# A change to a kernel

A Trainium2 kernel in raw Bass. Each change is traced through the code before it is run; then its result is given, and at the end why.

## The inputs

The reference program's inputs, by name, type and shape:

~~~text
L0_attn_x: float32 [8, 512, 128]
L0_attn_wq_w: float32 [128, 128]
L0_attn_wq_b: float32 [128]
L0_attn_wk_w: float32 [128, 128]
L0_attn_wk_b: float32 [128]
L0_attn_wv_w: float32 [128, 128]
L0_attn_wv_b: float32 [128]
L0_ffn_w1_w: float32 [512, 128]
L0_ffn_w1_s: float32 [512]
L0_ffn_w2_w: float32 [512, 128]
L0_ffn_w2_s: float32 [512]
L0_ffn_h1_w: float32 [512, 512]
L0_ffn_h1_s: float32 [512]
L0_ffn_h2_w: float32 [512, 512]
L0_ffn_h2_s: float32 [512]
L0_ffn_w3_w: float32 [128, 512]
L0_ffn_w3_s: float32 [128]
L1_attn_Wq: float32 [128, 128]
L1_attn_Wk: float32 [128, 128]
L1_attn_Wv: float32 [128, 128]
L1_attn_Wo: float32 [128, 128]
L1_ffn_w_gate: float32 [352, 128]
L1_ffn_w_up: float32 [352, 128]
L1_ffn_w_down: float32 [128, 352]
L2_attn_norm_w: float32 [128]
L2_attn_Wq: float32 [128, 128]
L2_attn_bq: float32 [128]
L2_attn_Wk: float32 [128, 128]
L2_attn_bk: float32 [128]
L2_attn_Wv: float32 [128, 128]
L2_attn_bv: float32 [128]
L2_attn_Wo: float32 [128, 128]
L2_attn_bo: float32 [128]
L2_ffn_wqkv: float32 [2, 128, 1536]
L2_ffn_q_scale: float32 [2, 64]
L2_ffn_k_scale: float32 [2, 64]
L2_ffn_wo: float32 [2, 512, 128]
L2_ffn_ln_g: float32 [2, 128]
L2_ffn_ln_b: float32 [2, 128]
L2_ffn_w1: float32 [2, 128, 682]
L2_ffn_b1: float32 [2, 682]
L2_ffn_w2: float32 [2, 341, 128]
L2_ffn_b2: float32 [2, 128]
L3_attn_Wk: float32 [32, 128]
L3_attn_Wv: float32 [32, 128]
L3_attn_Wq: float32 [32, 128]
L3_attn_Wo: float32 [128, 32]
L3_attn_ckw: float32 [32, 4]
L3_attn_ckb: float32 [32]
L3_attn_cvw: float32 [32, 4]
L3_attn_cvb: float32 [32]
L3_attn_cqw: float32 [32, 4]
L3_attn_cqb: float32 [32]
L3_attn_mW1: float32 [32, 32]
L3_attn_mW2: float32 [32, 32]
L3_attn_aW: float32 [32, 128]
L3_attn_ab: float32 [32]
L3_attn_eW: float32 [32, 128]
L3_attn_eb: float32 [32]
L3_attn_tW: float32 [32, 128]
L3_attn_tb: float32 [32]
L3_attn_norm_g: float32 [128]
L3_attn_gW: float32 [128, 128]
L3_attn_gb: float32 [128]
L3_ffn_w12: float32 [8, 512, 128]
L3_ffn_w3: float32 [8, 128, 256]
L3_ffn_gate_w: float32 [8, 128]
~~~

## The kernel

This version passes the check below. Parts that the changes do not touch are left out, as marked.

~~~python
from contextlib import ExitStack
import numpy as np
import concourse.bass as bass
from concourse import mybir
F32 = mybir.dt.float32
BF16 = mybir.dt.bfloat16
U32 = mybir.dt.uint32
ALU = mybir.AluOpType
ACT = mybir.ActivationFunctionType
AX = mybir.AxisListType
P = 128
BATCH, T, D = 8, 512, 128
NT = T // P
H, HD = 16, 8
NG = H // 4
EPS_LN = 1e-5
NEG = -1.0e30
HID0 = 512
I1, BLK = 352, 16
INNER, LH, LD, WIN, HID2 = 512, 8, 64, 64, 341
DM, CH = 32, 64
# ... lines 22 to 28 stand in the diff
    def tick(self, ins):
        self.n += 1
        ins.then_inc(self.sem, 1)
    def wait(self):
        if self.n:
            self.eng.wait_ge(self.sem, self.n)
    def do(self, ins):
        self.tick(ins)
        self.wait()
class Kit:
    def __init__(self, nc, ctx):
        self.nc = nc
        self.pool = [ctx.enter_context(nc.semaphore(f"sig{i}")) for i in range(POOL)]
        self.saved = ctx.enter_context(nc.semaphore("parts_saved"))
        self.spread = [ctx.enter_context(nc.semaphore(f"quad_spread{g}")) for g in range(NG)]
        self.factor_stored = ctx.enter_context(nc.semaphore("factor_stored"))
        self.late_landed = ctx.enter_context(nc.semaphore("late_landed"))
        first = self.pool[0].num
        assert [s.num for s in self.pool + [self.saved] + self.spread + [self.factor_stored]] == list(
            range(first, first + POOL + NG + 2))
    def clear(self, spread=False):
        first = self.pool[0].num
        self.nc.vector.sem_clear(range(first, first + (POOL + NG + 2 if spread else POOL)))
        self.nc.all_engine_barrier()
NAMED = {}
def sbuf(nc, ctx, name, shape, dt=F32):
    NAMED[name] = NAMED.get(name, 0) + 1
    if NAMED[name] > 1:
        name = f"{name}_{NAMED[name]}"
    return ctx.enter_context(nc.sbuf_tensor(name, shape, dt))
def keep_busy(nc, K, bank, n):
    for _ in range(n):
        nc.tensor.matmul(K.ps[:, bank, :], K.identb[:, :], K.filler[:, :], start=True, stop=True)
def fp4_blocks(nc, ch, V, Q, a, acc, sc, rs, npart, n):
    nb = n // BLK
    v = V.rearrange("p (b k) -> p b k", k=BLK)
    q = Q.rearrange("p (b k) -> p b k", k=BLK)
    A = a[0:npart, 0:n]
    C = acc[0:npart, 0:n]
    s, r = sc[0:npart, 0:nb], rs[0:npart, 0:nb]
    ch.do(nc.vector.tensor_reduce(s, v, AX.X, ALU.max, apply_absolute_value=True))
    yield
    ch.do(nc.vector.tensor_scalar(s, s, 1.0 / 6.0, 1e-12, ALU.mult, ALU.max))
    yield
    ch.do(nc.vector.reciprocal(r, s))
    yield
    ch.do(nc.vector.tensor_tensor(A.rearrange("p (b k) -> p b k", k=BLK), v,
                                  r.unsqueeze(2).to_broadcast([npart, nb, BLK]), ALU.mult))
    yield
    ch.do(nc.vector.scalar_tensor_tensor(A, A, -1.0, A, ALU.mult, ALU.max))
    yield
    ch.do(nc.vector.tensor_scalar(C, A, 5.0, 2.0, ALU.is_gt, ALU.mult))
    yield
    ch.do(nc.vector.scalar_tensor_tensor(C, A, 3.5, C, ALU.is_gt, ALU.add))
    yield
    ch.do(nc.vector.scalar_tensor_tensor(C, A, 2.5, C, ALU.is_gt, ALU.add))
    yield
    ch.do(nc.vector.tensor_scalar(C, C, 2.0, None, ALU.mult))
    yield
    for mid in (1.75, 1.25, 0.75, 0.25):
        ch.do(nc.vector.scalar_tensor_tensor(C, A, mid, C, ALU.is_gt, ALU.add))
        yield
    ch.do(nc.vector.tensor_scalar(A, V, 0.0, 2.0, ALU.is_ge, ALU.mult))
    yield
    ch.do(nc.vector.scalar_tensor_tensor(A, A, 1.0, C, ALU.subtract, ALU.mult))
    yield
    ch.do(nc.vector.tensor_scalar(s, s, 0.5, None, ALU.mult))
    yield
    ch.do(nc.vector.tensor_tensor(q, A.rearrange("p (b k) -> p b k", k=BLK),
                                  s.unsqueeze(2).to_broadcast([npart, nb, BLK]), ALU.mult))
    yield
def quantize_weights(nc, K, w, q, scr, ch, quantized):
    values = w[:, :, :].rearrange("p c d -> p (c d)")
    for _ in fp4_blocks(nc, ch, values, q[:, :, :].rearrange("p c d -> p (c d)"), *scr, P, 9 * D):
        pass
    nc.vector.engine_nop().then_inc(quantized, 1)
def weight_turns(K, q):
    turns = []
    for m in range(2):
        for c in range(3):
# ... lines 109 to 119 left out
def gated_layer_norm(nc, K):
    silu_done, vec, var_ready, rstd_ready, xn_ready, turned, evac = K.pool[0:7]
    with nc.Block() as block:
# ... lines 123 to 146 left out
        def _(pe):
            keep_busy(nc, K, 3, 18)
            for t in range(NT):
                pe.wait_ge(xn_ready, t + 1)
                nc.tensor.transpose(K.ps[:, 0, t * P:(t + 1) * P], K.xn[:, t, :], K.ident[:, :]).then_inc(turned, 1)
# ... lines 152 to 158 left out
def prepare(nc, K, layer, beside=None, then=None):
# ... lines 160 to 166 left out
    with ExitStack() as tmp:
# ... lines 168 to 172 left out
        with nc.Block() as block:
# ... lines 174 to 269 left out
            def _(pe):
                keep_busy(nc, K, 3, 13)
                for t in range(NT):
                    pe.wait_ge(xn_ready, t + 1)
                    nc.tensor.transpose(K.ps[:, 6, t * P:(t + 1) * P], K.xn[:, t, :], K.ident[:, :]).then_inc(turned, 1)
                if rms:
                    keep_busy(nc, K, 3, 9)
                    for t in range(NT):
                        pe.wait_ge(xr_ready, t + 1)
                        nc.tensor.transpose(K.ps[:, 7, t * P:(t + 1) * P], K.xr[:, t, :],
                                            K.ident[:, :]).then_inc(xr_turned, 1)
# ... lines 281 to 283 left out
                if rope:
# ... lines 285 to 289 left out
                    for m in range(2):
                        for t in range(NT):
                            mm = nc.tensor.transpose(K.ps[:, 4 + m, t * P:(t + 1) * P], qk[:, t, m * D:(m + 1) * D],
                                                     K.ident[:, :])
# ... lines 294 to 371 left out
def attention(nc, K, causal, wo=None, bo=None, combine=True, beside=None, after_store=False):
    (scored, reduced, turned, hi_ready, lo_ready, masked, rows, scored2, exped, weighed, oT_ready, oturned, vec,
# ... lines 374 to 403 left out
    with ExitStack() as tmp:
# ... lines 405 to 409 left out
        with nc.Block() as block:
            @block.tensor
            def _(pe):
# ... lines 413 to 444 left out
                for s in range(STEPS):
                    first, maxima, second, weigh, back = at_step(s)
                    for g in maxima:
                        pe.wait_ge(reduced, PER * (g + 1))
                        bank_read("maxima", g)
                        for t in range(NT):
                            mm = nc.tensor.transpose(K.ps[0:4, bank("maxima", g), t * P:(t + 1) * P],
                                                     nmax[:, t, 4 * g:4 * g + 4], K.ident[:, :])
                        mm.then_inc(turned, 1)
                    for g in back:
                        pe.wait_ge(oT_ready, g + 1)
                        for t in range(NT):
                            mm = nc.tensor.transpose(K.ps[:, 5, t * P:(t + 1) * P], oT[:, g % 2, t * P:(t + 1) * P],
                                                     K.ident[:, :])
# ... lines 459 to 468 left out
                    for q in weigh:
# ... lines 470 to 481 left out
                        mm.then_inc(weighed, 1)
                    beside.run(beside.on_tensor, s)
                beside.run(beside.on_tensor)
                if wo is not None:
                    pe.wait_ge(att_ready, NG)
                    for t in range(NT):
                        mm = nc.tensor.transpose(K.ps[:, 0, t * P:(t + 1) * P], K.att[:, t, :], K.ident[:, :])
# ... lines 489 to 496 left out
            def _(act):
                for s in range(-beside.BEFORE, STEPS):
# ... lines 499 to 505 left out
                    for m in second:
                        k = m % 16 // 4
                        q = m // 4
                        if q >= QUADS:
                            act.wait_ge(weighed, q - QUADS + 1)
# ... lines 511 to 514 left out
                    for q in weigh:
                        g, k = divmod(q, NT)
                        if k == NT - 1:
                            act.wait_ge(weighed, q + 1)
# ... lines 519 to 599 left out
        K.clear(spread=True)
# ... lines 601 to 603 left out
        self.nc, self.K = nc, K
# ... lines 605 to 614 left out
        nc, K = self.nc, self.K
# ... lines 616 to 645 left out
        nc, K = self.nc, self.K
# ... lines 647 to 664 left out
        nc, K = self.nc, self.K
# ... lines 666 to 674 left out
class Fp4Ffn(Beside):
# ... lines 676 to 682 left out
        self.nc, self.K = nc, K
# ... lines 684 to 690 left out
    def tensor(self, pe):
        nc, K = self.nc, self.K
        yield self.XQ_STEP
        pe.wait_ge(self.xq_ready, 1)
        for t in range(NT):
            mm = nc.tensor.transpose(K.ps[:, 7, t * P:(t + 1) * P], self.xq[:, t, :], K.ident[:, :])
# ... lines 697 to 707 left out
        for c in range(3):
# ... lines 709 to 714 left out
            for t in range(NT):
                mm = nc.tensor.transpose(K.ps[0:n, 6 + c % 2, t * P:(t + 1) * P], self.h[:, t, c * P:c * P + n],
                                         K.ident[:, :])
# ... lines 718 to 728 left out
        nc, K = self.nc, self.K
# ... lines 730 to 746 left out
        nc, K = self.nc, self.K
# ... lines 748 to 777 left out
def local_qkv(nc, K, ctx, L):
# ... lines 779 to 790 left out
    def tensor(pe, banks_free=None):
        for t in range(NT):
            mm = nc.tensor.transpose(K.ps[:, 7, t * P:(t + 1) * P], (K.y if L else K.xn)[:, t, :],
                                     K.ident[:, :])
# ... lines 795 to 809 left out
        def turn(t):
            for m in range(2):
# ... lines 812 to 814 left out
                for p in range(LH // 2):
                    mm = nc.tensor.transpose(K.ps[:, 6 + m, p * P:(p + 1) * P],
                                             qk[:, t % 2, m, p * P:(p + 1) * P], K.ident[:, :])
# ... lines 818 to 898 left out
def local_attention(nc, K, L):
    (scored, lowered, exped, zeroed, summed, inverted, scaled, turned, copied, kept, weighed, oT_ready,
# ... lines 901 to 903 left out
    with ExitStack() as tmp:
# ... lines 905 to 909 left out
        with nc.Block() as block:
            @block.tensor
            def _(pe):
# ... lines 913 to 929 left out
                def turn(w):
# ... lines 931 to 935 left out
                    for e in range(2):
                        if w:
                            pe.wait_ge((copied, kept)[e], w)
                        for i in range(2):
                            t = 2 * u + i
                            for k in range(max(t - 1, 0), t + 1):
                                o = (k + t - first) * P
                                mm = nc.tensor.transpose(K.ps[:, 4 + e, o:o + P],
                                                         probs[:, w % RING, e, i, (k - t + 1) * P:(k - t + 2) * P],
                                                         K.ident[:, :])
                        mm.then_inc(turned, 1)
                def weigh(p):
# ... lines 948 to 959 left out
                    mm.then_inc(weighed, 1)
# ... lines 961 to 980 left out
            def _(dve):
# ... lines 982 to 995 left out
                def copy(w):
# ... lines 997 to 999 left out
                    if p >= 2 and u == 0:
                        dve.wait_ge(weighed, p - 1)
# ... lines 1002 to 1016 left out
            def _(act):
# ... lines 1018 to 1028 left out
                def copy(w):
# ... lines 1030 to 1032 left out
                    if p >= 2 and u == 0:
                        act.wait_ge(weighed, p - 1)
                    nc.scalar.activation(pT[:, p % 2, 1, first * P:(first + n) * P], K.ps[:, 5, 0:n * P],
                                         ACT.Identity).then_inc(kept, 1)
                def output(p):
                    act.wait_ge(weighed, p + 1)
# ... lines 1039 to 1058 left out
class Glu(Beside):
# ... lines 1060 to 1062 left out
        self.nc, self.K, self.L = nc, K, L
# ... lines 1064 to 1073 left out
    def tensor(self, pe):
        nc, K, L = self.nc, self.K, self.L
        for t in range(NT):
            mm = nc.tensor.transpose(K.ps[:, self.y_bank, t * P:(t + 1) * P], K.y[:, t, :], K.ident[:, :])
# ... lines 1078 to 1080 left out
        for t in range(NT):
            mm = nc.tensor.transpose(K.ps[:, self.back_bank, t * P:(t + 1) * P], K.shT[:, t * P:(t + 1) * P],
                                     K.ident[:, :])
# ... lines 1084 to 1087 left out
        for t in range(NT):
            mm = nc.tensor.transpose(K.ps[:, self.turn_bank, t * P:(t + 1) * P], self.hn[:, t, :], K.ident[:, :])
# ... lines 1090 to 1113 left out
        nc, K, L = self.nc, self.K, self.L
# ... lines 1115 to 1144 left out
        nc, K = self.nc, self.K
# ... lines 1146 to 1150 left out
        nc, K, L = self.nc, self.K, self.L
# ... lines 1152 to 1165 left out
    K.v_tm = sbuf(nc, ctx, "v_tm", [P, NT, INNER])
    K.qT = sbuf(nc, ctx, "qT", [P, LH // 2, T])
    K.kT = sbuf(nc, ctx, "kT", [P, LH // 2, T])
    K.oT = sbuf(nc, ctx, "oT2", [P, LH // 2, T])
# ... lines 1170 to 1189 left out
def experts(nc, K, b, next_x):
    (gated, vec, e_in, e_done, h12, silu_done, hid_ready, out_done, used, top_read, projected, gate_projected,
     raw_ready, conv_ready, sig_done, abs_ready, exp_done, ln_done, aet_ready, y_ready, y_done, f_ready,
     stored, loaded) = K.pool[0:24]
    th = slice(64, 96)
    with ExitStack() as tmp:
# ... lines 1196 to 1210 left out
        fac = K.att
        with nc.Block() as block:
# ... lines 1213 to 1251 left out
            def _(act):
                act.wait_ge(e_in, 1)
                nc.scalar.activation(ex[:, :], ex[:, :], ACT.Exp).then_inc(e_done, 1)
                for n in range(2 * E3):
# ... lines 1256 to 1258 left out
                    if n == 5:
                        nc.scalar.activation(aet[0:64, :], K.ps[0:64, 5, :], ACT.Sigmoid,
# ... lines 1261 to 1272 left out
                nc.scalar.activation(K.y[:, :, :], K.y[:, :, :], ACT.Silu).then_inc(y_done, 1)
            @block.vector
            def _(dve):
# ... lines 1276 to 1313 left out
                def memory_part(e):
# ... lines 1315 to 1331 left out
                    if e == 4:
                        dve.wait_ge(gate_projected, 1)
                        ch.do(nc.vector.tensor_tensor(fac[:, :, :], K.ps[:, 6, :].rearrange("p (t d) -> p t d", t=NT),
                                                      K.g3_b[:, :].unsqueeze(1).to_broadcast([P, NT, D]), ALU.add))
                        ch.do(nc.vector.tensor_tensor(fac[:, :, :], fac[:, :, :],
# ... lines 1337 to 1354 left out
                dve.wait_ge(y_done, 1)
                nc.vector.tensor_tensor(fac[:, :, :], fac[:, :, :], K.y[:, :, :], ALU.mult).then_inc(f_ready, 1)
            @block.sync
            def _(sp):
                sp.dma_start(K.x_d[b, :, :].rearrange("(t p) d -> p t d", p=P), K.x[:, :, :]).then_inc(stored, 16)
                sp.wait_ge(stored, 16)
                sp.dma_start(K.x[:, :, :], next_x).then_inc(loaded, 16)
                sp.wait_ge(conv_ready, 1)
                sp.dma_start(K.kvq_d[b, :, :], conv[:, :]).then_inc(stored, 16)
                sp.wait_ge(sig_done, 1)
                sp.wait_ge(aet_ready, 1)
                sp.dma_start(K.aet_d[b, :, :], aet[:, :]).then_inc(stored, 16)
                sp.wait_ge(f_ready, 1)
                sp.dma_start(K.fac_d[b, :, :].rearrange("(t p) d -> p t d", p=P), fac[:, :, :]).then_inc(
                    K.factor_stored, 16)
                sp.wait_ge(stored, 48)
# ... lines 1371 to 1399 left out
def build_kernel(nc, A, out):
    NAMED.clear()
    with ExitStack() as ctx:
        K = Kit(nc, ctx)
        K.ps = ctx.enter_context(nc.psum_tensor("banks", [P, 8, 512], F32))
        K.x_d = nc.dram_tensor("x_scratch", [BATCH, T, D], F32, kind="Internal").ap()
        K.fac_d = nc.dram_tensor("factor_scratch", [BATCH, T, D], F32, kind="Internal").ap()
        K.parts_d = nc.dram_tensor("parts_scratch", [2, 3, H * HD, T], BF16, kind="Internal").ap()
        K.ones_d = nc.dram_tensor("ones_scratch", [2, H, T], BF16, kind="Internal").ap()
        K.kvq_d = nc.dram_tensor("kvq_scratch", [BATCH, 96, T], F32, kind="Internal").ap()
        K.aet_d = nc.dram_tensor("aet_scratch", [BATCH, 96, T], F32, kind="Internal").ap()
        def sb(name, shape, dt=F32, c=ctx):
            return sbuf(nc, c, name, shape, dt)
        K.ident = sb("ident", [P, P])
        K.neghalf = sb("neghalf", [P, 2 * NT * LH])
        K.stats = sb("stats", [P, NT, 6])
        K.mv = sb("mv", [P, NT, 2])
        K.var = sb("var", [P, NT])
        K.rstd = sb("rstd", [P, NT])
# ... lines 1419 to 1422 left out
def batch_loop(nc, K, ctx, A, out):
# ... lines 1424 to 1436 left out
    K.w0_qkv = whole("w0_qkv", loads=soon)
    K.b0_qkv = whole("b0_qkv", bc=True, loads=soon)
    K.w0_1, K.w0_2, K.w0_h1, K.w0_h2, K.w0_3 = [
        whole(n, loads=soon) for n in ("w0_1", "w0_2", "w0_h1", "w0_h2", "w0_3")]
    K.s0_1, K.s0_2, K.s0_h1, K.s0_h2 = [whole(n, loads=soon) for n in ("s0_1", "s0_2", "s0_h1", "s0_h2")]
    K.s0_3 = whole("s0_3", bc=True, loads=soon)
    K.w1_q, K.w1_k, K.w1_v, K.w1_o = [whole(n) for n in ("w1_q", "w1_k", "w1_v", "w1_o")]
    K.w_gu = sb("w_gu", [P, 2 * I1])
    K.w_down = sb("w_down", [P, 3, D])
    K.w2_q, K.w2_k, K.w2_v, K.w2_ao = [whole(n) for n in ("w2_q", "w2_k", "w2_v", "w2_ao")]
    K.b2_q, K.b2_k = whole("b2_q"), whole("b2_k")
    K.b2_v, K.b2_ao, K.rmsw = [whole(n, bc=True) for n in ("b2_v", "b2_ao", "rmsw")]
    K.w2_qkv, K.w2_o, K.w2_up, K.w2_down, K.b2_up, K.b2_down, K.ln2_g, K.ln2_b = [], [], [], [], [], [], [], []
# ... lines 1450 to 1462 left out
    K.w3_up, K.w3_down, K.w3_gate, K.w3_kvq, K.w3_aet, K.w3_g = [
        whole(n) for n in ("w3_up", "w3_down", "w3_gate", "w3_kvq", "w3_aet", "w3_g")]
    K.g3_b, K.norm3 = whole("g3_b", bc=True), whole("norm3", bc=True)
    K.conv_w, K.conv_b, K.b3_aet = whole("conv_w"), whole("conv_b"), whole("b3_aet")
    cos, sin = rope_tables()
    K.rope_cos = whole("rope_cos", nc.inline_tensor(cos, name="rope_cos_c").ap(), loads=soon)
    K.rope_sin = whole("rope_sin", nc.inline_tensor(sin, name="rope_sin_c").ap(), loads=soon)
    K.iota8 = whole("iota8", nc.inline_tensor(np.arange(E3, dtype=np.float32), name="iota8_c").ap(), bc=True)
    K.cosq, K.sinq, K.cosk, K.sink = [[sb(f"{n}{L}", [P, NT, LD]) for L in range(2)]
                                      for n in ("cosq", "sinq", "cosk", "sink")]
    K.x, K.xn, K.att, K.g = [sb(n, [P, NT, D]) for n in ("x", "xn", "att", "g")]
    K.v32 = sb("v32", [P, NT, H, 32])
    K.xnT = sb("xnT", [P, T])
    K.identb = sb("identb", [P, P], BF16)
    K.filler = sb("filler", [P, T], BF16)
    K.mask_q = sb("mask_q", [P, P], BF16)
    K.mask_k = sb("mask_k", [P, P], BF16)
    K.mask_bands = sb("mask_bands", [P, 3, P + WIN], BF16)
    soon.insert(0, (K.x[:, :, :], x_tiles(0)))
    with ExitStack() as tmp:
# ... lines 1483 to 1494 left out
        first.append((K.ident[:, :], nc.inline_tensor(np.eye(P, dtype=np.float32), name="ident_c").ap()))
# ... lines 1496 to 1498 left out
        K.late_loads = len(late)
        turns = weight_turns(K, q4)
        first_landed, soon_landed, filled, vec, pvec, quantized, turned, copied = K.pool[0:8]
        with nc.Block() as block:
# ... lines 1503 to 1544 left out
            def _(pe):
                pe.wait_ge(quantized, 1)
                for src, n, ps, _ in turns:
                    nc.tensor.transpose(ps, src, K.ident[0:n, 0:n]).then_inc(turned, 1)
        K.clear()
    with nc.Fori(0, BATCH) as b:
# ... lines 1551 to 1555 left out
        with rows():
            with ExitStack() as prep:
                K.parts = sbuf(nc, prep, "parts", [P, 2, 3, T], BF16)
                ffn = TernaryFfn(nc, K, prep).start(nc)
                prepare(nc, K, 0, beside=ffn)
                attention(nc, K, False, beside=ffn, after_store=True)
        with rows():
            with ExitStack() as prep:
                K.parts = sbuf(nc, prep, "parts", [P, 2, 3, T], BF16)
                ffn = Fp4Ffn(nc, K, prep).start(nc)
                prepare(nc, K, 1, beside=ffn)
                attention(nc, K, True, K.w1_o, beside=ffn)
        with ExitStack() as two:
            K.xr, K.y = [sbuf(nc, two, n, [P, NT, D]) for n in ("xr", "y")]
            K.shT = sbuf(nc, two, "shT", [P, T])
            with ExitStack() as prep:
                K.xrT = sbuf(nc, prep, "xrT", [P, T])
                K.parts = sbuf(nc, prep, "parts", [P, 2, 3, T], BF16)
                local_buffers(nc, K, prep)
                with ExitStack() as scratch:
                    prepare(nc, K, 2, then=local_qkv(nc, K, scratch, 0))
                    K.clear()
                local_attention(nc, K, 0)
            with rows() as both:
                attention(nc, K, True, K.w2_ao, K.b2_ao, combine=False, beside=Glu(nc, K, both, 0, False))
            local_sublayer(nc, K, 1)
            with ExitStack() as tmp:
                run_alone(nc, K, Glu(nc, K, tmp, 1, True))
            gated_layer_norm(nc, K)
        with ExitStack() as three:
            K.y = sbuf(nc, three, "y3", [P, NT, D])
            experts(nc, K, b, x_tiles(b + 1))
def memory(nc, K, ctx, A, out):
    def sb(name, shape, dt=F32):
        return sbuf(nc, ctx, name, shape, dt)
    G, J, R = 2, 4, 4
    wo, mw, mean_w, blocks = sb("wo3", [P, J, D]), sb("mw", [P, 3, 32]), sb("mean_w", [96, 3, CH]), sb("blocks", [P, 1, J, CH])
    aet = sb("aet_in", [96, BATCH, T])
    k_in, v_in, q_f = [sb(n, [P, G, T]) for n in ("k_all", "v_all", "q_all")]
    k_f, v_f, nth_s = [sb(n, [P, NCH, P]) for n in ("k", "v", "nth")]
    x = sb("x_back", [P, BATCH, NT, D])
    om_et, Es, C = sb("om_et", [P, 2, J, T]), sb("Es", [P, J, T]), sb("C", [P, J, T])
    om, et = om_et[:, 0, :, :], om_et[:, 1, :, :]
    fac = om_et[:, :, :, :].rearrange("p m j (t d) -> p (m j) t d", d=D)
    om_s, et_s, Ea, imp, A_s, B_s = [
        sb(n, [P, G, T]) for n in ("om_s", "et_s", "E_all", "impulse", "A_all", "B_all")]
    k_t, v_t = [sb(n, [P, NCH, P]) for n in ("k_tok", "v_tok")]
    ksq = sb("k_squares", [P, NCH, P])
    nth_t, k_sum = [sb(n, [P, NCH, J]) for n in ("nth_tok", "k_sum")]
    ident2 = sb("ident2", [P, CH])
    W, S, Wd, Sd, WS = [sb(n, [P, 2, G, 32]) for n in ("W", "S", "W_decayed", "S_decayed", "S_share")]
    W2 = sb("W2", [P, G, 32])
    W1T_bd, W2T_bd = [sb(n, [P, R, G, P]) for n in ("W1T_bd", "W2T_bd")]
    S_bd = sb("S_bd", [P, R, 2, G, P])
    W2_bd = sb("W2_bd", [P, 1, G, P])
    sg_f, sg_t, sg_r, h_t, dp_f, z_sq, hr, hra, hrb, ds, dst = [
        sb(n, [P, P]) for n in ("sg_f", "sg_t", "sg_r", "h_tok", "dp", "dz_sq", "hr", "hr_a", "hr_b",
                                "ds", "ds_part")]
    h_f, hp_sq = sb("h", [P, R, P]), sb("hp_sq", [P, 2, P])
    q_bd, hr_bd = sb("q_bd", [P, G, J, NCH, CH]), sb("hr_bd", [P, G, J, CH])
    qa, qb = sb("q_a", [P, G, T]), sb("q_b", [P, G, T])
    dzp, uw = sb("dz_dp", [P, 2, P]), sb("u_w", [P, R, 2, P])
    ec = sb("ec", [P, 2, J, 2, 32])
    m1, m2 = sb("m1", [P, R, J, CH]), sb("m2", [P, J, CH])
    hp, z_sum, n2, gain, sc = [sb(n, [P, J]) for n in ("hp", "z_sum", "n2", "gain", "sc")]
    hp_sum = sb("hp_sum", [P, 2, J])
    ends = sb("ends", [P, 2, NCH, J])
    keys_s = sb("keys_scaled", [P, 2, P])
    ret = sb("ret", [P, G, T])
    sq, part = v_in, k_in[:, :, :].rearrange("p n (j d) -> p n j d", d=D)
    ss, rstd = sb("out_ss", [P, 2, J]), sb("out_rstd", [P, 2, J])
    mean = np.full((96, 3, CH), 0.0, np.float32)
    for m in range(3):
        mean[32 * m:32 * m + 32, m, :] = 1.0 / 32
    block = np.ascontiguousarray(np.kron(np.eye(J, dtype=np.float32), np.ones((32, CH), np.float32)).reshape(P, 1, J, CH))
    consts = [(blocks[:, :, :, :], nc.inline_tensor(block, name="blocks_c").ap())]
    for j in range(J):
        q = slice(32 * j, 32 * j + 32)
        consts += [(wo[q, j, :], A["w3_o"]), (mw[q, :, :], A["mem_w"])]
    (const_in, kvq_in, x_in, meant, om_ready, et_ready, spread, sp_act, sp_dve, k_turned, v_turned, t_copied, n_turned,
# ... lines 1636 to 1643 stand in the diff
    j32 = lambda t: t.rearrange("p (j d) -> p j d", d=32)
    units = lambda c: {4: [(0, 0)], 5: [(0, 1)], 6: [(1, 0)], 7: [(1, 1)]}.get(c, [])
    out_bank = lambda i: 1 if i in (5, 7) else 7
    order = [(t, g) for t in range(NT) for g in range(G)]
    first_bd = lambda t, n: t[:, n, :, :].rearrange("p g (j n) -> p g j n", n=32)
    diagonal = lambda src: src.unsqueeze(2).to_broadcast([P, G, J, 32])
    mask = blocks[:, :, :, 0:32].to_broadcast([P, G, J, 32])
    with nc.Block() as block:
        @block.sync
        def _(sp):
            sp.wait_ge(K.factor_stored, 16)
    K.clear()
    with nc.Block() as block:
        @block.sync
        def _(sp):
            sp.dma_start(mean_w[:, :, :], nc.inline_tensor(mean, name="mean_c").ap()).then_inc(mean_in, 16)
            for b in (0, 4, 1, 5, 2, 6, 3, 7):
                sp.dma_start(aet[:, b, :], K.aet_d[b, :, :]).then_inc(aet_in[b % 4], 16)
# ... lines 1662 to 1670 stand in the diff
                             x[:, 4 * g:4 * g + 4, t, :]).then_inc(stored, 16)
            sp.wait_ge(stored, 16 * len(order))
        @block.scalar
        def _(act):
            for m, dst_ in enumerate((k_in, v_in, q_f)):
                src = K.kvq_d[:, 32 * m:32 * m + 32, :].rearrange("(g j) p t -> j p g t", j=J)
                for j in range(J):
                    act.dma_start(dst_[32 * j:32 * j + 32, :, :], src[j]).then_inc(q_in if m == 2 else kvq_in, 16)
            act.wait_ge(bd_clear, 2)
            for j in range(J):
# ... lines 1681 to 1686 stand in the diff
                                     bias=1.0).then_inc(om_ready, 1)
            for g in range(G):
                act.wait_ge(spread, 3 * g + 1)
                nc.scalar.activation(om_s[:, g, :], K.ps[:, 3 * g, :], ACT.Identity, scale=-0.1,
                                     bias=1.0).then_inc(sp_act, 1)
                act.wait_ge(spread, 3 * g + 3)
                nc.scalar.activation(nth_s[:, :, g * CH:(g + 1) * CH],
                                     K.ps[:, 3 * g + 2, :].rearrange("p (c t) -> p c t", t=CH), ACT.Identity,
                                     scale=-0.02).then_inc(sp_act, 1)
            for n in range(2):
                act.wait_ge(k_turned, n + 1)
                nc.scalar.activation(k_t[:, 4 * n:4 * n + 4, :], K.ps[:, 6 + n, :].rearrange("p (c d) -> p c d", d=P),
                                     ACT.Identity).then_inc(t_copied, 1)
            for n in range(2):
# ... lines 1701 to 1709 stand in the diff
            def squares(i):
                act.wait_ge(o_done, i + 1)
                nc.scalar.activation(sq[:, i % 2, :], K.ps[:, out_bank(i), :], ACT.Square).then_inc(sq_done, 1)
            def scale(i):
                act.wait_ge(rs_done, i + 1)
                if i >= 2:
                    act.wait_ge(y_done, i - 1)
                for j in range(J):
                    nc.scalar.activation(part[:, i % 2, j, :], K.ps[:, out_bank(i), j * D:(j + 1) * D], ACT.Identity,
                                         scale=rstd[:, i % 2, j:j + 1]).then_inc(part_done, 1)
            def gate(c):
                act.wait_ge(zr_done, c + 1)
                nc.scalar.activation(g2(sg_r[:, :]), K.ps[:, 5:7, 0:CH], ACT.Sigmoid).then_inc(sgr, 1)
            def spread_retrieved(c):
                act.wait_ge(hr_done, c + 1)
                if c:
                    act.wait_ge(g2_done, c)
                else:
                    act.wait_ge(bd_clear, 3)
                for j in range(J):
                    q = slice(32 * j, 32 * j + 32)
                    nc.scalar.activation(hr_bd[q, :, j, :], g2(hr[:, :])[q, :, :], ACT.Identity).then_inc(hbd_done, 1)
            for c in range(NCH):
                act.wait_ge(z_fdone, c + 1)
                nc.scalar.activation(sg_f[:, :], K.ps[:, 0, 0:P], ACT.Sigmoid).then_inc(sgf, 1)
                act.wait_ge(z_tdone, c + 1)
                if c:
                    act.wait_ge(ds_done, c)
                nc.scalar.activation(sg_t[:, :], K.ps[:, 1, 0:P], ACT.Sigmoid).then_inc(sgt, 1)
                if c:
                    act.wait_ge(w2_turned, c)
                    for j in range(J):
                        q = slice(32 * j, 32 * j + 32)
                        nc.scalar.activation(W2_bd[q, 0, :, q], W2[q, :, :], ACT.Identity).then_inc(w3_done, 1)
                act.wait_ge(ht_done, c + 1)
                nc.scalar.activation(hp_sq[:, 0, :], h_t[:, :], ACT.Square).then_inc(h_squared, 1)
                for t, g in units(c - 1):
                    scale(2 * t + g)
                if c >= 2:
                    spread_retrieved(c - 2)
                act.wait_ge(dp_done, 2 * c + 2)
                nc.scalar.activation(hp_sq[:, 1, :], dzp[:, 1, :], ACT.Square).then_inc(p_squared, 1)
                if c:
                    act.wait_ge(s_done, c)
                    for j in range(J):
                        q = slice(32 * j, 32 * j + 32)
                        nc.scalar.activation(S_bd[q, c % R, :, :, q].rearrange("p m g d -> p (m g) d"),
                                             S[q, :, :, :].rearrange("p m g d -> p (m g) d"), ACT.Identity).then_inc(s_bd, 1)
                if c >= 3:
                    keep(c - 3)
                for t, g in units(c):
                    squares(2 * t + g)
                if c >= 1:
                    gate(c - 1)
            scale(3)
            spread_retrieved(NCH - 2)
            keep(NCH - 3)
            gate(NCH - 1)
            for i in (4, 5):
                squares(i)
            spread_retrieved(NCH - 1)
            keep(NCH - 2)
            for i in (4, 5):
                scale(i)
            keep(NCH - 1)
            for i in (6, 7):
                squares(i)
            for i in (6, 7):
                scale(i)
        @block.tensor
        def _(pe):
            pe.wait_ge(mean_in, 16)
            for j in range(J):
                pe.wait_ge(aet_in[j], 32)
                for m in range(2):
                    for g in range(G):
                        mm = nc.tensor.matmul(K.ps[64 * g:64 * g + 64, 2 * j + m, :], mean_w[:, m, :], aet[:, 4 * g + j, :],
                                              start=True, stop=True, tile_position=(0, 64 * g))
                    mm.then_inc(meant, 1)
            for g in range(G):
# ... lines 1790 to 1796 left out
            pe.wait_ge(laid_out, 2)
            pe.wait_ge(om_ready, J)
            pe.wait_ge(et_ready, J)
            for src, turned, used in ((k_f, k_turned, 0), (v_f, v_turned, 2)):
                for c in range(NCH):
                    if used and c % 4 == 0:
                        pe.wait_ge(t_copied, c // 4 + 1)
                    mm = nc.tensor.transpose(K.ps[:, 6 + c // 4, c % 4 * P:(c % 4 + 1) * P], src[:, c, :], K.ident[:, :])
# ... lines 1805 to 1808 left out
            for c in range(NCH):
                mm = nc.tensor.transpose(K.ps[:, 4 + c // 4, c % 4 * P:(c % 4 + 1) * P], nth_s[:, c, :], K.ident[:, :])
            mm.then_inc(n_turned, 1)
            pe.wait_ge(nth_ready, 1)
# ... lines 1813 to 1831 left out
            def first_products(c):
                pe.wait_ge(q_in, 16 * (J + BATCH))
# ... lines 1834 to 1847 left out
            def second_products(c):
                pe.wait_ge(hbd_done, J * (c + 1))
# ... lines 1850 to 1860 left out
            def project(i):
                t, g = order[i]
                pe.wait_ge(kept, 2 * t + 2)
                if i >= 6:
                    pe.wait_ge(part_done, 4 * (i - 1))
                elif i and i != 5:
                    pe.wait_ge(part_done, 4 * i)
# ... lines 1868 to 1881 left out
                pe.wait_ge(h_done, c + 1)
                pe.wait_ge(w2_done, c + 1)
                for g in range(G):
                    mm = nc.tensor.matmul(K.ps[:, 2, g * CH:(g + 1) * CH], W2T_bd[:, c % R, g, :],
                                          h_f[:, c % R, g * CH:(g + 1) * CH], start=True, stop=True)
                mm.then_inc(pf_done, 1)
                pe.wait_ge(ht_done, c + 1)
                for g in range(G):
                    mm = nc.tensor.matmul(K.ps[64 * g:64 * g + 64, 1, 0:P], h_f[:, c % R, g * CH:(g + 1) * CH],
                                          W2T_bd[:, c % R, g, :], start=True, stop=True, tile_position=(0, 64 * g))
                mm.then_inc(pt_done, 1)
                pe.wait_ge(dp_done, 2 * c + 1)
                pe.wait_ge(w3_done, 1 + J * c)
                for g in range(G):
                    mm = nc.tensor.matmul(K.ps[64 * g:64 * g + 64, 0, 0:P], dp_f[:, g * CH:(g + 1) * CH],
                                          W2_bd[:, 0, g, :], start=True, stop=True, tile_position=(0, 64 * g))
                mm.then_inc(dh_done, 1)
                first_products(c)
                if c >= 3:
                    second_retrieval(c - 3)
                for t, g in units(c):
                    project(2 * t + g)
                if c + 1 == NCH:
                    first_retrieval(c - 1)
                    continue
                for m in range(2):
                    pe.wait_ge(ec_done, 2 * c + m + 1)
                    for g in range(G):
                        half = slice(64 * g, 64 * g + 64)
                        for j in range(J):
                            mm = nc.tensor.matmul(K.ps[32 * j:32 * j + 32, 2 + g, m * 64:(m + 1) * 64],
                                                  keys_s[half, m, 32 * j:32 * j + 32],
                                                  ec[half, m, j, :, :].rearrange("p x d -> p (x d)"),
                                                  start=(m == 0), stop=(m == 1),
                                                  tile_position=(64 * g, 32 * j))
                mm.then_inc(upd_done, 1)
                if c >= 1:
                    first_retrieval(c - 1)
            second_products(NCH - 3)
            second_retrieval(NCH - 3)
            first_retrieval(NCH - 1)
            for i in (4, 5):
                project(i)
            second_products(NCH - 2)
            second_retrieval(NCH - 2)
            second_products(NCH - 1)
            second_retrieval(NCH - 1)
            for i in (6, 7):
                project(i)
        @block.gpsimd
        def _(pool):
            chunks = lambda t: t[:, :, :].rearrange("p c (g t) -> p g c t", g=G)
            nc.gpsimd.memset(q_bd[:, 0, :, :, :], 0.0).then_inc(bd_clear, 1)
            nc.gpsimd.memset(q_bd[:, 1, :, :, :], 0.0).then_inc(bd_clear, 1)
            nc.gpsimd.memset(hr_bd[:, :, :, :], 0.0).then_inc(bd_clear, 1)
            nc.gpsimd.memset(S_bd[:, :, :, :, :], 0.0).then_inc(bd_clear, 1)
            pool.wait_ge(ident_set, 2)
            nc.gpsimd.tensor_copy(C[:, :, :].rearrange("p j (c t) -> p (j c) t", t=CH),
                                  ident2[:, :].unsqueeze(1).to_broadcast([P, J * NCH, CH])).then_inc(ident_set, 1)
            pool.wait_ge(kvq_in, 16 * 2 * J)
            nc.gpsimd.tensor_copy(chunks(k_f), k_in[:, :, :].rearrange("p g (c t) -> p g c t", t=CH)).then_inc(laid_out, 1)
            nc.gpsimd.tensor_copy(chunks(v_f), v_in[:, :, :].rearrange("p g (c t) -> p g c t", t=CH)).then_inc(laid_out, 1)
            def retrieved_shares(c):
                pool.wait_ge(hr_done, c + 1)
                if c:
                    pool.wait_ge(r_done, c)
                nc.gpsimd.tensor_tensor(g2(hra[:, :]), g2(hr[:, :]), at(A_s, c), ALU.mult).then_inc(hab_done, 1)
                nc.gpsimd.tensor_tensor(g2(hrb[:, :]), g2(hr[:, :]), at(B_s, c), ALU.mult).then_inc(hab_done, 1)
            def inverse_root(i):
                pool.wait_ge(ss_done, i + 1)
                nc.gpsimd.tensor_tensor(rstd[:, i % 2, :], ss[:, i % 2, :], K.neghalf[:, 0:J],
                                        ALU.pow).then_inc(rs_done, 1)
            def add(i):
                t, g = order[i]
                pool.wait_ge(part_done, 4 * i + 4)
                pool.wait_ge(x_in, 16 * 2 * BATCH)
                nc.gpsimd.tensor_tensor(part[:, i % 2, :, :], part[:, i % 2, :, :], fac[:, 4 * g:4 * g + 4, t, :],
                                        ALU.mult).then_inc(weighed, 1)
                pool.wait_ge(weighed, i + 1)
                nc.gpsimd.tensor_tensor(x[:, 4 * g:4 * g + 4, t, :], x[:, 4 * g:4 * g + 4, t, :], part[:, i % 2, :, :],
# ... lines 1962 to 1971 stand in the diff
                    pool.wait_ge(q_in, 16 * (J + BATCH))
                    for share, coefficient in ((qa, A_s), (qb, B_s)):
                        pool.wait_ge(ab_ready, 2)
                        nc.gpsimd.tensor_tensor(share[:, :, :], q_f[:, :, :], coefficient[:, :, :], ALU.mult).then_inc(qab_done, 1)
                for t, g in units(c):
                    inverse_root(2 * t + g)
            retrieved_shares(NCH - 3)
            add(2)
            retrieved_shares(NCH - 2)
            for i in (4, 5):
                inverse_root(i)
            add(3)
            retrieved_shares(NCH - 1)
            for i in (4, 5):
                add(i)
            for i in (6, 7):
                inverse_root(i)
            for i in (6, 7):
                add(i)
        @block.vector
        def _(dve):
            ch = Chain(dve, vec)
            by_chunk = lambda t: t[:, :, :].rearrange("p n (c t) -> p (n c) t", t=CH)
            flat = lambda t: t[:, :, :].rearrange("p n t -> p (n t)")
            nc.vector.memset(wo[:, :, :], 0.0).then_inc(wo_clear, 1)
            nc.vector.tensor_copy(ident2[0:64, :], K.ident[0:64, 0:64]).then_inc(ident_set, 1)
            nc.vector.tensor_copy(ident2[64:128, :], K.ident[64:128, 64:128]).then_inc(ident_set, 1)
            ch.tick(nc.vector.memset(S[:, :, :, :], 0.0))
            ch.tick(nc.vector.memset(imp[:, :, :], 0.0))
            dve.wait_ge(const_in, 16 * len(consts))
            for m in range(2):
                ch.tick(nc.vector.tensor_copy(W[:, m, :, :], mw[:, m, :].unsqueeze(1).to_broadcast([P, G, 32])))
            ch.tick(nc.vector.tensor_copy(W2[:, :, :], mw[:, 2, :].unsqueeze(1).to_broadcast([P, G, 32])))
            ch.wait()
            for bd, src, done in ((W1T_bd, W[:, 0, :, :], w1_done), (W2T_bd, W[:, 1, :, :], w2_done),
                                  (W2_bd, W2[:, :, :], w3_done)):
                nc.vector.tensor_tensor(first_bd(bd, 0), diagonal(src), mask, ALU.mult).then_inc(done, 1)
            for j in range(J):
                dve.wait_ge(meant, 2 * j + 2)
                nc.vector.tensor_scalar(et[:, j, :], K.ps[:, 2 * j + 1, :], 0.9, 0.05, ALU.mult,
                                        ALU.add).then_inc(et_ready, 1)
            for g in range(G):
                dve.wait_ge(spread, 3 * g + 2)
                nc.vector.tensor_scalar(et_s[:, g, :], K.ps[:, 3 * g + 1, :], 0.9, 0.05, ALU.mult,
                                        ALU.add).then_inc(sp_dve, 1)
            dve.wait_ge(et_ready, J)
            dve.wait_ge(om_ready, J)
            ch.tick(nc.vector.memset(by_chunk(om)[:, :, 0:1], 0.0))
            ch.tick(nc.vector.memset(by_chunk(et)[:, :, 0:1], 0.0))
            dve.wait_ge(ident_set, 3)
            ch.wait()
            ch.do(nc.vector.tensor_tensor_scan(flat(Es), flat(et), flat(C), 0.0, ALU.mult, ALU.add))
            ch.tick(nc.vector.tensor_tensor_scan(flat(C), flat(om), flat(Es), 0.0, ALU.mult, ALU.add))
            dve.wait_ge(t_copied, 2)
            ch.wait()
            for e, t in enumerate((Es, C)):
                ch.tick(nc.vector.tensor_copy(ends[:, e, :, :].rearrange("p c j -> p j c"),
                                              t[:, :, :].rearrange("p j (c t) -> p j c t", t=CH)[:, :, :, CH - 1]))
            ch.do(nc.vector.tensor_tensor(ksq[:, :, :], k_t[:, :, :], k_t[:, :, :], ALU.mult))
            ch.tick(nc.vector.tensor_reduce(k_sum[:, :, :], ksq[:, :, :].rearrange("p c (j d) -> p c j d", d=32), AX.X,
                                            ALU.add))
            dve.wait_ge(n_turned, 1)
            ch.wait()
            nc.vector.tensor_copy(nth_t[:, :, :], K.ps[:, 4:6, :].rearrange("p n (c j d) -> p (n c) j d", j=J, d=32)[
                :, :, :, 0]).then_inc(nth_ready, 1)
            ch.wait()
            dve.wait_ge(nth_ready, 1)
            dve.wait_ge(laid_out, 2)
            dve.wait_ge(bd_clear, 4)
            def shares():
                dve.wait_ge(sp_act, 4)
                dve.wait_ge(sp_dve, 2)
                ch.do(nc.vector.tensor_copy(by_chunk(imp)[:, :, 0:1], by_chunk(et_s)[:, :, 0:1]))
                ch.do(nc.vector.memset(by_chunk(et_s)[:, :, 0:1], 0.0))
                ch.do(nc.vector.tensor_tensor_scan(flat(Ea), flat(et_s), flat(imp), 0.0, ALU.mult, ALU.add))
                ch.do(nc.vector.tensor_copy(by_chunk(imp)[:, :, 0:1], by_chunk(om_s)[:, :, 0:1]))
                ch.do(nc.vector.memset(by_chunk(om_s)[:, :, 0:1], 0.0))
                nc.vector.tensor_tensor_scan(flat(B_s), flat(om_s), flat(Ea), 0.0, ALU.mult, ALU.add).then_inc(ab_ready, 1)
                nc.vector.tensor_tensor_scan(flat(A_s), flat(om_s), flat(imp), 0.0, ALU.mult, ALU.add).then_inc(ab_ready, 1)
                dve.wait_ge(ab_ready, 2)
            def retrieved(c):
                dve.wait_ge(sgr, c + 1)
                if c:
                    dve.wait_ge(hab_done, 2 * c)
                    dve.wait_ge(hbd_done, J * c)
                nc.vector.tensor_tensor(g2(hr[:, :]), K.ps[:, 5:7, 0:CH], g2(sg_r[:, :]), ALU.mult).then_inc(hr_done, 1)
# ... lines 2058 to 2063 left out
            def mean_squares(i):
                dve.wait_ge(sq_done, i + 1)
                if i >= 2:
                    dve.wait_ge(rs_done, i - 1)
# ... lines 2068 to 2071 left out
            for c in range(NCH):
# ... lines 2073 to 2094 left out
                dve.wait_ge(h_squared, c + 1)
                dve.wait_ge(p_squared, c + 1)
# ... lines 2097 to 2137 left out
                nc.vector.transpose(W2[:, :, :].rearrange("p g d -> p (g d)"),
                                    W[:, 1, :, :].rearrange("p g d -> p (g d)")).then_inc(w2_turned, 1)
# ... lines 2140 to 2213 left out
def kernel(**inputs):
# ... lines 2215 to 2220 left out
    out = nc.dram_tensor("out_0", (BATCH, T, D), F32, kind="ExternalOutput").ap()
# ... lines 2222 to 2224 left out
~~~

## The check

Each version is built for the chip and then run in the instruction-level simulator with its race detector on. The run must end, and the outputs must be finite and agree with the reference within bounds. A version can fail by a data race, a semaphore race, a deadlock, NaN or inf, wrong values, a read of memory that it has not written, or a refusal by the build. The simulator fills memory that was never written with NaN and refuses most reads of bytes that still belong to an earlier tile. The race detector takes semaphore waits and drains, with what follows from them, as order. Queue order serves between TensorE's matmuls and transposes, except in the row-tile case below; on another engine it does not order a compute instruction's write after an earlier compute instruction's read, whatever the distance. It also counts as data races, when nothing orders them, two engines on one PSUM bank and 32-partition quadrant, reads included; two matmuls from different row tiles of one tiling mode into one bank and quadrant; and two Pool instructions in which different Q7 cores both read or both write the same 16 partitions, the cores being counted from each operand's start partition. A wait on an engine's compute instruction covers its earlier compute instructions. Most reads of SBUF or PSUM bytes last written under another tensor's name are refused, padding included.

## Change 1, to the kernel above

~~~diff
--- before.py
+++ after.py
@@ -22,7 +22,7 @@
 E3, H3 = 8, 256
 NCH = T // CH
 PREPARED = -11
-POOL = 68
+POOL = 67
 class Chain:
     def __init__(self, eng, sem):
         self.eng, self.sem, self.n = eng, sem, 0
@@ -1636,8 +1636,8 @@
      nth_ready, vec, ident_set, z_fdone, z_tdone, sgf, sgt, h_done, ht_done, ds_done, pf_done, pt_done, dp_done,
      dh_done, n2_done, pow_done, ec_done, uw_done, upd_done, w1_done, w2_done, w3_done, s_done, s_bd, qab_done,
      g1_done, m1_done, zr_done, sgr, hr_done, hab_done, g2_done, m2_done, r_done, kept, o_done, sq_done, ss_done,
-     rs_done, y_done, part_done, stored, laid_out, ds_part, ab_ready, wo_clear, qbd_done, hbd_done, w2_turned, h_squared,
-     p_squared, weighed, bd_clear, mean_in, q_in) = K.pool[0:68]
+     rs_done, y_done, part_done, stored, laid_out, ab_ready, wo_clear, hbd_done, w2_turned, h_squared,
+     p_squared, weighed, bd_clear, mean_in, q_in, warmed) = K.pool[0:67]
     aet_in = K.spread
     at = lambda t, c: t[:, :, c * CH:(c + 1) * CH]
     g2 = lambda t: t.rearrange("p (g t) -> p g t", g=G)
@@ -1662,9 +1662,10 @@
             sp.wait_ge(wo_clear, 1)
             for i, (dst_, src) in enumerate(consts):
                 sp.dma_start(dst_, src).then_inc(const_in, 16)
-            sp.wait_ge(q_in, 16 * (J + BATCH))
+            sp.wait_ge(nth_ready, 1)
             for b in range(BATCH):
                 sp.dma_start(x[:, b, :, :], K.x_d[b, :, :].rearrange("(t p) d -> p t d", p=P)).then_inc(x_in, 16)
+                sp.dma_start(fac[:, b, :, :], K.fac_d[b, :, :].rearrange("(t p) d -> p t d", p=P)).then_inc(x_in, 16)
             for i, (t, g) in enumerate(order):
                 sp.wait_ge(y_done, i + 1)
                 sp.dma_start(out[4 * g:4 * g + 4, t * P:(t + 1) * P, :].rearrange("j p d -> p j d"),
@@ -1681,6 +1682,8 @@
                 for g in range(G):
                     act.dma_start(q_bd[32 * j:32 * j + 32, g, j, :, :],
                                   K.kvq_d[4 * g + j, 64:96, :].rearrange("p (c t) -> p c t", t=CH)).then_inc(q_in, 16)
+            act.wait_ge(q_in, 16)
+            nc.scalar.activation(sg_r[0:32, 0:4], q_f[0:32, 0, 0:4], ACT.Sigmoid).then_inc(warmed, 1)
             for j in range(J):
                 act.wait_ge(meant, 2 * j + 1)
                 nc.scalar.activation(om[:, j, :], K.ps[:, 2 * j, :], ACT.Identity, scale=-0.1,
@@ -1701,9 +1704,6 @@
                 act.wait_ge(v_turned, n + 1)
                 nc.scalar.activation(v_t[:, 4 * n:4 * n + 4, :], K.ps[:, 6 + n, :].rearrange("p (c d) -> p c d", d=P),
                                      ACT.Identity).then_inc(t_copied, 1)
-            act.wait_ge(nth_ready, 1)
-            for b in range(BATCH):
-                act.dma_start(fac[:, b, :, :], K.fac_d[b, :, :].rearrange("(t p) d -> p t d", p=P)).then_inc(x_in, 16)
             def keep(c):
                 act.wait_ge(r_done, c + 1)
                 nc.scalar.activation(at(ret, c), K.ps[:, 5:7, 0:CH], ACT.Identity).then_inc(kept, 1)
@@ -1962,10 +1962,10 @@
                                         ALU.add).then_inc(y_done, 1)
             for c in range(NCH):
                 pool.wait_ge(z_tdone, c + 1)
+                if c >= 3:
+                    retrieved_shares(c - 3)
                 for t, g in units(c - 2):
                     add(2 * t + g)
-                if c >= 3:
-                    retrieved_shares(c - 3)
                 pool.wait_ge(n2_done, c + 1)
                 nc.gpsimd.tensor_tensor(gain[:, :], n2[:, :], K.neghalf[:, 0:J], ALU.pow).then_inc(pow_done, 1)
                 if c == 0:
~~~

### Trace

1. The diff, hunk by hunk.
 - `POOL` goes from 68 to 67.
 - The name tuple loses `ds_part` and `qbd_done`, gains `warmed`, and is sliced `K.pool[0:67]`.
 - SP: the gate before the `x` loads changes from `q_in` to `nth_ready`. Eight `fac` loads join the `x` loads there, all on `x_in`.
 - ACT: a new wait `act.wait_ge(q_in, 16)` and a new Sigmoid reading `q_f[0:32, 0, 0:4]`, writing `sg_r[0:32, 0:4]`, incrementing `warmed`.
 - ACT: the `nth_ready` wait and the eight `fac` DMAs are removed.
 - Pool: `retrieved_shares(c - 3)` moves ahead of `add(...)` in each trip.

2. Semaphore count. The tuple had 68 names; minus two plus one is 67, which matches the slice and `POOL`. The `Kit` assertion sums `POOL + NG + 2`: 67 pool, one saved, four spread, one factor, so 67 + 4 + 2 = 73 on both sides. `experts` takes `[0:24]`, `gated_layer_norm` `[0:7]`, and the preamble `[0:8]`, all within 67. Whether a left-out line still names `ds_part` or `qbd_done`, or takes a longer slice, cannot be seen. No printed line uses either name.

3. SP, the `fac` loads. `fac` is a view of `om_et`, so its bytes are those of `om` and `et`. Could a load overwrite them while DVE still reads? The last printed readers are `tensor_tensor_scan(flat(Es), flat(et), ...)`, done through `ch.do`, and `tensor_tensor_scan(flat(C), flat(om), ...)`, ticked on `vec`. After the second comes `ch.wait()`, before the `ends` copies, and only later `.then_inc(nth_ready, 1)`. So `nth_ready` at 1 implies both scans are complete. The ACT writes of `om` are covered by `dve.wait_ge(om_ready, J)`, and the DVE writes and memsets of `et` are earlier DVE work. SP waits `nth_ready` directly before the loads. That ordering is closed for the printed readers; lines 1790-1796 are left out.

4. SP, the `x` loads. They no longer wait for `q_in`. `x` is its own tensor `x_back`, and the printed readers are Pool's `add`, which waits `pool.wait_ge(x_in, 16 * 2 * BATCH)` = 256. SP issues 8 + 8 DMAs of 16 each, 256 in all, so the wait asks for the whole total and no partial count is involved. The source `x_d` was stored in `experts`, with `sp.wait_ge(stored, 48)`, and a barrier in `K.clear()` follows. `fac_d` is covered by `sp.wait_ge(K.factor_stored, 16)` before that barrier.

5. Can SP's new gate make a cycle? `nth_ready` needs `n_turned` from PE, the `nth_s` activations on ACT, and `t_copied`. ACT's printed work up to those needs `q_in`, `meant`, `spread`, `k_turned`, `v_turned`; none needs `x_in` or a DMA after SP's new gate. SP has issued `mean_w`, `aet` and the constants earlier. No cycle appears.

6. ACT, the new wait. What increments `q_in`? With `m == 2`, four DMAs issue: `act.dma_start(dst_[32 * j:32 * j + 32, :, :], src[j]).then_inc(q_in if m == 2 else kvq_in, 16)`. Then for j = 0..3 and g = 0..1, eight `q_bd` DMAs issue, each `.then_inc(q_in, 16)`. The total is 12 x 16 = 192, which agrees with the other waits, `16 * (J + BATCH)` = 192.
 The new line waits for 16 after all twelve are issued, with nothing waiting between them. The needed bytes, `q_f` partitions 0..31, come from the m = 2, j = 0 transfer alone. Must the first 16 increments be that transfer's? The Trainium skill's DMA page says completion is not FIFO per issuing engine, and that two in-flight DMAs sharing a semaphore can fill a count before the earlier one has fully landed. Queue order on ACT does not help.

7. A hand run of that count. A 32-partition `q_f` load can use 16 engines, each posting +1 as its share lands. Suppose 15 shares of j = 0 have landed and one engine lags. One early share of j = 1, or of a `q_bd` transfer, brings `q_in` to 16. The wait passes while some of `q_f` partitions 0..31 is still unwritten. Alternatively a whole `q_bd` DMA supplies all 16. Different increments can therefore meet this wait.
 Does another wait rescue it? `act.wait_ge(bd_clear, 2)` concerns Pool memsets and precedes the `q_bd` DMAs. No 192 wait stands on ACT before the Sigmoid. The question stays open, and two consequences follow: the wait is ambiguous, and the Sigmoid's `q_f` read is unordered against the DMA write.

8. The contrast with the other shared semaphores is instructive. `aet_in` is split by `b % 4` and waited at 32, the full count of its two DMAs; `kvq_in` is waited at 16 * 2 * J = 128; `const_in` at `16 * len(consts)`; `x_in` at 256. In `experts`, `stored` is waited at 16 before its second DMA is issued. Of the printed DMA waits in `memory`, `q_in` at 16 is the one that asks for a part of concurrent increments.

9. The Sigmoid's other side. `sg_r` is next written by ACT in `gate(0)`, after `zr_done`. The DVE readers in `retrieved` wait `sgr`. The write is SBUF float32 from an SBUF source, legal on ScalarE, 32 partitions from 0. `warmed` has no waiter and is simply counted. No fault here beyond the input.

10. Pool reorder. At c = 3, `retrieved_shares(0)` waits `hr_done` 1, with no add beside it. At c = 6, `retrieved_shares(3)` waits `hr_done` 4 and `r_done` 3, then `add(0)` waits `part_done` 4. Could `hr_done` 4 depend on `add(0)`? It needs `sgr` 4 from ACT's `gate(3)` at c = 4, `hab_done` 6 from Pool's c = 5, and `hbd_done` 12 from ACT's `spread_retrieved(2)` at c = 4. `y_done` is first needed on ACT by `scale(2)` at c = 7. At c = 7, `retrieved_shares(4)` needs `gate(4)` at ACT's c = 5 and `hab_done` 8, which Pool gave at c = 6 before `add(0)`. The tail after the loop is unaltered. DVE's exact placement of `retrieved` is left out, but the printed dependencies show no cycle.

11. Weighing. The count, the SP gate, the `fac` overlay and the Pool order hold on the printed lines. The fault is `act.wait_ge(q_in, 16)`, met early in `memory` on ACT's queue. The ambiguity of the wait exists on every schedule, since twelve DMAs are in flight on one semaphore. The unordered `q_f` read follows from it and comes one instruction later. The forecast is a semaphore race at this wait, with a data race on `q_f` as the nearest alternative.

Verdict before the run: it fails with a semaphore race (chance of passing: 6 in 100).

### Result

The version failed with a semaphore race.

~~~text
SemaphoreRace: Activation (I-5844) waits for semaphore $165 sig65 >= 16, which can be met by Activation (I-5830) (incremented it to 16) and also by Activation (I-5842) (incremented it to 192): on hardware the wait may pass after either.
~~~

## Trying a fix

Steps 6 and 7 found it: the wait for `sig65 >= 16` is `act.wait_ge(q_in, 16)`; I-5842 brings the count to 192, the twelfth transfer's total. The early Sigmoid needs initialised input, not `q_f`; `K.ident` supplies it without waiting on any transfer.

~~~diff
--- before.py
+++ after.py
@@ -1683,6 +1683,5 @@
                     act.dma_start(q_bd[32 * j:32 * j + 32, g, j, :, :],
                                   K.kvq_d[4 * g + j, 64:96, :].rearrange("p (c t) -> p c t", t=CH)).then_inc(q_in, 16)
-            act.wait_ge(q_in, 16)
-            nc.scalar.activation(sg_r[0:32, 0:4], q_f[0:32, 0, 0:4], ACT.Sigmoid).then_inc(warmed, 1)
+            nc.scalar.activation(sg_r[0:32, 0:4], K.ident[0:32, 0:4], ACT.Sigmoid).then_inc(warmed, 1)
             for j in range(J):
                 act.wait_ge(meant, 2 * j + 1)
~~~

The partial wait is gone, and with it the unordered read of `q_f`; the remaining printed `q_in` waits ask for all 192. `K.ident` is loaded before the batch loop and only read in the printed part of `memory`. `gate(0)` overwrites `sg_r` after PE work that waits `om_ready`, which follows the early Sigmoid on ACT. The remaining risk is a second fault in the moved loads or the Pool order, involving left-out lines. Chance of passing: 86 in 100.

The patched version passed the check.

The run confirms that the patched version passes the check; it was not run on a chip. The patch cures the fault: the partial wait and the `q_f` read it failed to protect are both gone. The early Sigmoid and every other hunk of the change stay, and no order is added. The moved loads and the Pool order passed only together with the rest; no run tested them alone. The other printed wait for part of a semaphore's DMA increments, `sp.wait_ge(stored, 16)` in `experts`, is safe, because every later increment of `stored` is issued after it.

## Why change 1 failed

The deciding rule is in the message: a wait that different increments can meet is a semaphore race. The Trainium skill's DMA page gives the reason, that completion is not FIFO per issuing engine. The passing kernel was protected because its printed waits on `q_in` asked for `16 * (J + BATCH)`.

On a chip the wait could pass early (not run). The printed code throws the result away: `gate(0)` rewrites all of `sg_r`, and no printed line waits on `warmed`. Outputs would likely survive.

The trace in hindsight. The forecast was right, by the right cause: steps 6 and 7 decided it.

One phrase in step 6 is false: "with nothing waiting between them". `act.wait_ge(bd_clear, 2)` stands between the four `q_f` loads and the eight `q_bd` loads, as step 7 itself says. It orders none of them against each other, so the finding stands. Two lists are also short: step 4 omits a printed reader of `x`, SP's store to `out`, which waits `y_done` and so follows `add`; step 5 omits ACT's wait on `bd_clear`, which Pool's first memsets meet. Neither changes those steps' findings.

The data race on `q_f` named in steps 7 and 11 was not reported; the patched version lacks that read. Steps 2, 3 and 10 leaned partly on left-out lines. The patched version's pass, which keeps the semaphore count, the SP loads and the Pool order, settles those doubts for the check only.

To carry over. When a new wait is added on a semaphore that several DMAs in flight increment, check that every increment it does not count is ordered after the wait or after the increments it does count. Where the DMAs already issued are unordered among themselves, as here, only their full total meets this; a part of it identifies no transfer, not even the first one issued.
